# A change to a kernel

A Trainium2 kernel in raw Bass. Each change is traced through the code before it is run; then its result is given, and at the end why.

## The inputs

From the reference program:

~~~python
kernel_name = 'mk_cond_resid_d2_seqx_r4_f5b6bb'
~~~

The reference program's inputs, by name, type and shape:

~~~text
x: float32 [16, 256, 256]
cond_1024: float32 [16, 256]
L0_cond_Wx: float32 [256, 1024]
L0_cond_Wh: float32 [256, 1024]
L0_cond_b: float32 [1024]
L1_cond_base_up: float32 [256, 256]
L1_cond_base_down: float32 [256, 256]
L1_cond_ln_gamma: float32 [256]
L1_cond_ln_beta: float32 [256]
L1_cond_W1: float32 [256, 256]
L1_cond_bias1: float32 [256]
L1_cond_W2: float32 [256, 8192]
L1_cond_bias2: float32 [8192]
~~~

## The kernel

This version passes the check below. Parts that the changes do not touch are left out, as marked.

~~~python
from contextlib import ExitStack
import concourse.bass as bass
from concourse import mybir
F32 = mybir.dt.float32
ALU = mybir.AluOpType
ACT = mybir.ActivationFunctionType
AX = mybir.AxisListType
B, T, D, H = 16, 256, 256, 256
G = 4
P = 128
NQ, NM, C = 4, 2, 32
TB = 8
NBLK = T // TB
RANK = 8
GC = 3 * C
OC = NM * C
ZW = NM * GC + OC
OG = NM
XQ = NQ
XW = G * H // XQ
LN_EPS = 1e-5
QUARTERS = (1, 2, 0, 3)
W_STEPS = 5
EARLY = 3
N_PIECES = 8
PIECES = ((0, 0, 0, 2, 2, 4, 5, 7, 8), (0, 1, 2, 3, 4, 5, 6, 7, 8), (0, 1, 2, 3, 4, 5, 6, 7, 8))
EVACUATE_AT = (1, 3, 5, 7)
N_X = 4
WARM_UP = 4
def lstm_adapter(nc, x, cond, Wx, Wh, b, base_up, base_down, gamma, beta, W1, bias1, W2, bias2, out):
    ctx = ExitStack()
    with ctx:
        def sb(name, shape):
            return ctx.enter_context(nc.sbuf_tensor(name, shape, F32))
        def psum(name):
            return ctx.enter_context(nc.psum_tensor(name, [P, 512], F32))
        def sem(name):
            return ctx.enter_context(nc.semaphore(name))
        ident = sb("ident", [P, P])
        zeros = sb("zeros", [P, P])
        ones = sb("ones", [P, P])
        gelu_0 = sb("gelu_0", [1, 1])
# ... lines 43 to 45 left out
        b_row = sb("b_row", [1, G * H])
        wx = sb("wx", [P, NM, G * H])
        wh = sb("wh", [P, NM, G * H])
        b_all = sb("b_all", [P, G * H])
        down_raw = sb("down_raw", [P, NM, D])
        down = sb("down", [P, NM, D])
        up_raw = sb("up_raw", [P, NM, D])
        up_t = sb("up_t", [P, 2, D])
        a1_t = sb("a1_t", [P, D])
# ... lines 55 to 64 left out
        c_t = sb("c_t", [P, 2, B])
        w1 = sb("w1", [P, 2, D])
        b1_col = sb("b1_col", [P, 2])
        hid_win = sb("hid_win", [P, 2, 3 * B])
        w2_tiles = [sb(f"w2_{n}", [P, 2, D * RANK]) for n in range(3)]
        w2 = {q: w2_tiles[n % 3] for n, q in enumerate(QUARTERS)}
        b2_row = sb("b2_row", [2, 4, D * RANK])
        w_tmp = sb("w_tmp", [P, 2, D])
        x_nat = [sb(f"x_nat{i}", [P, D]) for i in range(2)]
        x_t = [sb(f"x_t{i}", [P, NM, P]) for i in range(N_X)]
        proj = [sb(f"proj{i}", [P, G * H]) for i in range(2)]
        seed = [sb(f"seed{i}", [P, TB, ZW]) for i in range(2)]
        h_first = sb("h_first", [P, NM, B])
        gates = [[sb(f"gates{i}_{m}", [P, 4 * B]) for m in range(NM)] for i in range(2)]
        gate_o = sb("gate_o", [P, NM * B])
        prod = [sb(f"prod{m}", [P, 2 * B]) for m in range(NM)]
        h_t = [sb(f"h_t{i}", [P, NM, TB, 32]) for i in range(2)]
        xp = [sb(f"xp{i}", [P, NM, P]) for i in range(2)]
        xp_early = [sb(f"xp_early{i}", [P, NM, P]) for i in range(EARLY)]
        lanes = range(2)
        u_own = [sb(f"u_own{i}", [P, P]) for i in lanes]
        v_own = [sb(f"v_own{i}", [P, P]) for i in lanes]
        act_t = [sb(f"act_t{i}", [P, 2, P]) for i in lanes]
        y_t = sb("y_t", [P, NM, P])
        y_nat = [[sb(f"y_nat{lane}_{i}", [P, D]) for i in range(2)] for lane in lanes]
        z_bank = [psum(f"z{m}") for m in range(NM)]
        o_bank = psum("z_o")
        aux = psum("aux")
        out_bank = psum("out_bank")
        x_bank = [psum(f"x_bank{i}") for i in range(2)]
        tanc_bank = psum("tanc")
        tanc = [tanc_bank[:, 0:B], o_bank[:, 2 * OC:2 * OC + B]]
        zt = [z_bank[m][:, GC:2 * GC] for m in range(NM)]
        zt_o = o_bank[:, OC:2 * OC]
        mid_bank, up_bank = (aux, x_bank[0]), (out_bank, x_bank[1])
        consts_made = sem("consts_made")
        zeroed = sem("zeroed")
        w_loaded = {n: sem(f"{n}_loaded") for n in
                    ("wx_if", "wx_og", "wh", "b", "down", "up", "ln", "cond", "w1", "b2row")}
        w2_loaded = [sem(f"w2_loaded{q}") for q in range(4)]
        wx_ready, wh_ready = sem("wx_ready"), sem("wh_ready")
# ... lines 106 to 108 left out
        bits_set = sem("bits_set")
        seeds_zeroed = sem("seeds_zeroed")
        h0_psum = sem("h0_psum")
        ln_step, ln_pow = sem("ln_step"), sem("ln_pow")
        cond_t_psum, cond_t_ready = sem("cond_t_psum"), sem("cond_t_ready")
        hidden_psum, hidden_ready = sem("hidden_psum"), sem("hidden_ready")
        up_psum, up_ready = sem("up_psum"), sem("up_ready")
        w_psum, w_copied = sem("w_psum"), sem("w_copied")
        wt_psum, wt_ready = sem("wt_psum"), sem("wt_ready")
        x_loaded = [sem(f"x_loaded{i}") for i in range(2)]
        xt_psum, xt_ready = sem("xt_psum"), sem("xt_ready")
        xz_psum, xz_ready = sem("xz_psum"), sem("xz_ready")
        seed_loaded = [sem(f"seed_loaded{i}") for i in range(2)]
        both = range(NM)
        seeded = [sem(f"seeded{m}") for m in both]
        seeded_o, zo_ready, gate_o_ready = sem("seeded_o"), sem("zo_ready"), sem("gate_o_ready")
        z_ready = [sem(f"z_ready{m}") for m in both]
        gates_ready = [sem(f"gates_ready{m}") for m in both]
        prod_ready = [sem(f"prod_ready{m}") for m in both]
        cell_ready = [sem(f"cell_ready{m}") for m in both]
        tanc_ready = [sem(f"tanc_ready{m}") for m in both]
        turned = [sem(f"turned{m}") for m in both]
        turned_o = sem("turned_o")
        ht_ready = [sem(f"ht_ready{m}") for m in both]
        xp_ready = sem("xp_ready")
        u_psum, u_ready = ([sem(f"{n}{i}") for i in lanes] for n in ("u_psum", "u_ready"))
# ... lines 135 to 140 left out
        def gate_cols(t, gate):
            quadrants = t[:, :].rearrange("p (j n) -> p j n", n=ZW)
            if gate == 2:
                return quadrants[:, :, NM * GC:ZW].rearrange("p j (m c) -> p m j c", c=C)
            place = {0: 0, 1: 1, 3: 2}[gate]
            return quadrants[:, :, 0:NM * GC].rearrange("p j (m g c) -> p g m j c", m=NM, c=C)[:, place]
        class Blk:
            def __init__(self, it, par, shift=0):
                self.k = it * 2 + par + shift
                self.par, self.turn, self.p = self.k % 2, self.k // 2, par
            def plus(self, n):
                return Blk(0, 0, self.k + n)
            def at_least(self, n):
                return self.k >= n
            def exists(self):
                return 0 <= self.k < NBLK
        def schedule(one_block):
            for pair in range(NBLK // 2):
                for par in range(2):
                    one_block(Blk(pair, par), pair < NBLK // 2 - 1)
        class Job:
            def __init__(self, blk, lane):
                self.blk, self.lane = blk, lane
                self.seq = blk.plus(-EARLY) if lane == 0 else blk
                self.xp = xp[blk.par] if lane == 0 else xp_early[blk.k]
        def follower(k):
            return Job(k.plus(-1), 0) if k.at_least(EARLY + 1) else None
        def early(k):
            n = k.k - (NBLK - 2)
            return Job(Blk(0, 0, n), 1) if 0 <= n < EARLY else None
        def deferred(k):
            return k.plus(-1).k < NBLK - 2
        end = Blk(NBLK // 2, 0)
        last, last_early = follower(end), early(end)
        @block.sync
        def _(sp):
            def load_x(f):
                first = f.k * TB
                if f.at_least(2):
                    sp.wait_ge(xt_psum, f.k - 1)
                sp.dma_start(x_nat[f.par][:, :], x[:, first:first + TB, :]).then_inc(x_loaded[f.par], 16)
            def load_seed(f):
                consumed = f.k * TB - TB
                if f.at_least(2):
                    for gone in (*seeded, seeded_o):
                        sp.wait_ge(gone, consumed)
                else:
                    sp.wait_ge(seeds_zeroed, f.k + 1)
                sp.wait_ge(xz_ready, f.k * XQ + XQ)
                for j in range(NQ):
                    sp.dma_start(seed[f.par][32 * j:32 * j + B, :, :], proj[f.par][:, ZW * j:ZW * (j + 1)])\
                      .then_inc(seed_loaded[f.par], 16)
            def store_y(a):
                first = a.blk.k * TB
                sp.wait_ge(y_copied[a.lane], a.seq.k + 1)
                sp.dma_start(out[:, first:first + TB, :], y_nat[a.lane][a.seq.par][:, :])\
                  .then_inc(stored[a.lane][a.seq.par], 16)
            by_half = "(m p) n -> p m n"
            def load_cols(dst, src, lo, src_lo, n, name):
                sp.dma_start(dst[:, :, lo:lo + n], src.rearrange(by_half, m=NM)[:, :, src_lo:src_lo + n])\
                  .then_inc(w_loaded[name], 16)
            w2_q = W2.rearrange("(k p) (q n) -> q p k n", p=P, q=4)
            def load_w2(q):
                sp.dma_start(w2[q][:, :, :], w2_q[q]).then_inc(w2_loaded[q], 16)
            load_x(Blk(0, 0))
            sp.dma_start(b_row[:, :], b.rearrange("(a n) -> a n", a=1)).then_inc(w_loaded["b"], 16)
            load_cols(wx, Wx, 0, 0, 2 * H, "wx_if")
            load_cols(wx, Wx, 2 * H, 2 * H, 2 * H, "wx_og")
            sp.dma_start(c_in[:, :], cond).then_inc(w_loaded["cond"], 16)
            load_cols(wh, Wh, 2 * H, 3 * H, H, "wh")
            load_cols(wh, Wh, 0, 0, 2 * H, "wh")
            load_cols(wh, Wh, 3 * H, 2 * H, H, "wh")
            load_x(Blk(0, 1))
            sp.dma_start(c_gamma[:, :], gamma.partition_broadcast(B)).then_inc(w_loaded["ln"], 16)
            sp.dma_start(c_beta[:, :], beta.partition_broadcast(B)).then_inc(w_loaded["ln"], 16)
            load_seed(Blk(0, 0))
            load_x(Blk(0, 0, 2))
            sp.dma_start(w1[:, :, :], W1.rearrange("(k p) n -> p k n", p=P)).then_inc(w_loaded["w1"], 16)
            sp.dma_start(b1_col[:, :], bias1.rearrange("(k p) -> p k", p=P),
                         allow_slow_non_contiguous=True).then_inc(w_loaded["w1"], 16)
            load_cols(up_raw, base_up, 0, 0, D, "up")
            load_w2(QUARTERS[0])
            load_seed(Blk(0, 1))
            load_cols(down_raw, base_down, 0, 0, D, "down")
            def one_block(k, front):
                if k.plus(3).exists():
                    load_x(k.plus(3))
                if not k.at_least(1):
                    load_w2(QUARTERS[1])
                if front:
                    load_seed(k.plus(2))
                if not k.at_least(1):
                    load_w2(QUARTERS[2])
                if not k.at_least(2) and k.k == 1:
                    sp.wait_ge(w_psum, 1)
                    load_w2(QUARTERS[3])
                done = follower(k.plus(-1))
                if done and done.seq.exists():
                    store_y(done)
                if early(k):
                    store_y(early(k))
            schedule(one_block)
            store_y(follower(Blk(NBLK // 2 - 1, 1)))
            store_y(last_early)
            store_y(last)
            for lane, jobs in enumerate((NBLK - EARLY, EARLY)):
                for i in range(2):
                    sp.wait_ge(stored[lane][i], 16 * ((jobs + 1 - i) // 2))
        @block.scalar
        def _(act):
            act.wait_ge(zeroed, 1)
            act.activation(gelu_0[:, :], zeros[0:1, 0:1], ACT.Gelu)
            def evacuate_x(f):
                act.wait_ge(xt_psum, f.k + 1)
                if f.at_least(N_X):
                    act.wait_ge(xp_ready, (f.k - N_X + 1) * 2)
                act.activation(x_t[f.k % N_X][:, :, :],
                               aux[:, 0:NM * P].rearrange("p (m t) -> p m t", m=NM), ACT.Copy,
                               scale=2.0).then_inc(xt_ready, 1)
            def seed_bank(buf, s, m):
                act.activation(z_bank[m][:, 0:GC], seed[buf][:, s, GC * m:GC * (m + 1)], ACT.Copy)\
                   .then_inc(seeded[m], 1)
            def seed_o(buf, s):
                act.activation(o_bank[:, 0:OC], seed[buf][:, s, NM * GC:ZW], ACT.Copy).then_inc(seeded_o, 1)
            def gelu_mid(a):
                act.wait_ge(mid_psum[a.lane], a.seq.k + 1)
                if a.seq.at_least(1):
                    act.wait_ge(out_psum[a.lane], a.seq.k)
                act.activation(act_t[a.lane][:, :, :],
                               mid_bank[a.lane][:, 0:2 * P].rearrange("p (l t) -> p l t", l=2),
                               ACT.Gelu).then_inc(act_ready[a.lane], 1)
            def copy_y(a):
                act.wait_ge(y_psum[a.lane], a.seq.k + 1)
                if a.seq.at_least(2):
                    act.wait_ge(stored[a.lane][a.seq.par], a.seq.turn * 16)
                act.activation(y_nat[a.lane][a.seq.par][:, :], up_bank[a.lane][:, 0:D], ACT.Copy).then_inc(y_copied[a.lane], 1)
            def make_weights(k, s):
                if k == 0 and s == 3:
                    act.wait_ge(w_loaded["w1"], 32)
                    act.wait_ge(hidden_psum, 1)
                    for i in range(2):
                        act.activation(hid_win[:, i, B:2 * B], aux[:, i * B:(i + 1) * B], ACT.Gelu,
                                       bias=b1_col[:, i:i + 1]).then_inc(hidden_ready, 1)
                if k == 0 and s in (4, 5):
                    act.wait_ge(up_psum, s - 3)
                    act.activation(up_t[:, s - 4, :], out_bank[:, 0:D], ACT.Copy).then_inc(up_ready, 1)
                if 0 <= (k - 1) * TB + s < 4 * W_STEPS and ((k - 1) * TB + s) % W_STEPS == W_STEPS - 1:
                    n = ((k - 1) * TB + s) // W_STEPS
                    q = QUARTERS[n]
                    act.wait_ge(w_psum, n + 1)
                    src = out_bank[:, 0:D]
                    if q == 0:
                        ins = act.activation(a1_t[:, :], src, ACT.Copy)
                    elif q == 1:
                        ins = act.activation(w_tmp[:, 0, :], src, ACT.Copy)
                    elif q == 2:
                        ins = act.activation(w_tmp[:, 1, :], src, ACT.Copy, scale=0.5)
                    else:
                        ins = act.activation(b2_t[:, :], src, ACT.Copy)
                    ins.then_inc(w_copied, 1)
                if k == 2 and s in (2, 6):
                    n = s // 4
                    act.wait_ge(wt_psum, n + 1)
                    act.activation((b1_w, a2_w)[n][:, :, :], aux[:, 0:2 * P].rearrange("p (l t) -> p l t", l=2),
                                   ACT.Copy).then_inc(wt_ready, 1)
            def double_g(t, lo, ready):
                act.activation(t[:, :, lo:lo + H], t[:, :, lo:lo + H], ACT.Copy, scale=2.0).then_inc(ready, 1)
            evacuate_x(Blk(0, 0))
            act.wait_ge(w_loaded["wx_og"], 16)
            double_g(wx, 3 * H, wx_ready)
            evacuate_x(Blk(0, 1))
            act.wait_ge(w_loaded["wh"], 48)
            double_g(wh, 2 * H, wh_ready)
            act.wait_ge(bits_set, 1)
            act.wait_ge(seed_loaded[0], 16 * NQ)
            for m in both:
                seed_bank(0, 0, m)
            seed_o(0, 0)
            def one_block(k, front):
                a, e, done = follower(k), early(k), follower(k.plus(-1))
                for s in range(TB):
                    n = k.k * TB + (s + 1)
                    more = s < TB - 1 or front or k.p == 0
                    ahead, s_next = (k, s + 1) if s < TB - 1 else (k.plus(1), 0)
                    def gates_of(m):
                        act.wait_ge(turned[m], n)
                        act.activation(gates[s % 2][m][:, 0:3 * B].rearrange("p (g b) -> p g b", b=B),
                                       zt[m].rearrange("p (g c) -> p g c", c=C)[:, :, 0:B], ACT.Tanh,
                                       scale=0.25).then_inc(gates_ready[m], 1)
                    def tanh_o():
                        act.wait_ge(turned_o, n)
                        act.activation(gate_o[:, :].rearrange("p (m b) -> p m b", b=B),
                                       zt_o.rearrange("p (m c) -> p m c", c=C)[:, :, 0:B], ACT.Tanh,
                                       scale=0.25).then_inc(gate_o_ready, 1)
                    def tanh_cell(m):
                        act.wait_ge(cell_ready[m], n)
                        act.activation(tanc[m], gates[(s + 1) % 2][m][:, 3 * B:4 * B], ACT.Tanh,
                                       scale=0.5).then_inc(tanc_ready[m], 1)
                    gates_of(0)
                    gates_of(1)
                    tanh_o()
                    tanh_cell(0)
                    if more:
                        act.wait_ge(gates_ready[0], n)
                        seed_bank(ahead.par, s_next, 0)
                    tanh_cell(1)
                    if more:
                        act.wait_ge(gates_ready[1], n)
                        seed_bank(ahead.par, s_next, 1)
                        act.wait_ge(gate_o_ready, n)
                        act.wait_ge(ht_ready[1], n + 1)
                        seed_o(ahead.par, s_next)
                    if s == TB - 2 and (front or k.p == 0):
                        ahead = k.plus(1)
                        act.wait_ge(seed_loaded[ahead.par], (ahead.turn + 1) * (16 * NQ))
                    if s == 0 and not k.at_least(1):
                        evacuate_x(k.plus(2))
                    if not k.at_least(EARLY + 1):
                        make_weights(k.k, s)
                    if s == 2 and e:
                        gelu_mid(e)
                    if s == 3 and a:
                        gelu_mid(a)
                    if s == (4 if deferred(k) else 0) and done and done.seq.exists():
                        copy_y(done)
                    if s == 7 and e:
                        copy_y(e)
                    if s == (6 if a else 7) and k.plus(3).exists():
                        evacuate_x(k.plus(3))
            schedule(one_block)
            copy_y(follower(Blk(NBLK // 2 - 1, 1)))
            gelu_mid(last_early)
            gelu_mid(last)
# ... lines 374 to 376 left out
        def _(pe):
            def transpose_x(f, halves):
                if 0 in halves:
                    pe.wait_ge(x_loaded[f.par], (f.turn + 1) * 16)
                for m in halves:
                    ins = pe.transpose(aux[:, m * P:(m + 1) * P], x_nat[f.par][:, m * P:(m + 1) * P], ident[:, :])
                if 1 in halves:
                    ins.then_inc(xt_psum, 1)
            def project(f, pieces):
                for i in pieces:
                    q, kc = i // 2, i % 2
                    if i == 0:
                        pe.wait_ge(xt_ready, f.k + 1)
                    if kc == 0 and not f.at_least(1):
                        if q == 0:
                            pe.wait_ge(w_loaded["wx_if"], 16)
                        if q == 1:
                            pe.wait_ge(b_ready, 3)
                        if q == 2:
                            pe.wait_ge(w_loaded["wx_og"], 16)
                        if q == 3:
                            pe.wait_ge(wx_ready, 1)
                    if kc == 0 and (f.at_least(1) or q >= 2):
                        pe.wait_ge(xz_ready, f.k * XQ + (q - 1))
                    ins = pe.matmul(x_bank[q % 2][:, 0:XW], x_t[f.k % N_X][:, kc, :], wx[:, kc, q * XW:(q + 1) * XW],
                                    start=(kc == 0), stop=(kc == 1))
                    if kc == 1:
                        ins.then_inc(xz_psum, 1)
            def down_rank(a):
                if a.lane == 0 and a.seq.at_least(1):
                    pe.wait_ge(v_ready[0], a.seq.k)
                pe.wait_ge(wt_ready, 2)
                pe.wait_ge(xp_ready, a.blk.k * 2 + 2)
                for m in both:
                    ins = pe.matmul(mid_bank[a.lane][:, 0:P], a2_w[:, m, :], a.xp[:, m, :],
                                    start=(m == 0), stop=(m == 1))
                ins.then_inc(u_psum[a.lane], 1)
            def down_full(a, parts):
                for i in parts:
# ... lines 416 to 420 left out
                    cols = slice(l * P, (l + 1) * P)
                    lhs, rhs = ((down[:, part, cols], a.xp[:, part, :]) if part < 2 else
                                (b2_t[:, cols], u_own[a.lane][:, :]))
                    ins = pe.matmul(mid_bank[a.lane][:, cols], lhs, rhs, start=(part == 0), stop=(part == 2))
                    if i == 5:
                        ins.then_inc(mid_psum[a.lane], 1)
            def up_rank(a):
                pe.wait_ge(act_ready[a.lane], a.seq.k + 1)
                for l in range(2):
                    ins = pe.matmul(mid_bank[a.lane][:, 0:P], b1_w[:, l, :], act_t[a.lane][:, l, :],
                                    start=(l == 0), stop=(l == 1))
                ins.then_inc(v_psum[a.lane], 1)
# ... lines 433 to 468 left out
            def transpose_y(a, halves):
                if 0 in halves:
                    pe.wait_ge(y_ready[a.lane], a.seq.k + 1)
                for m in halves:
                    ins = pe.transpose(up_bank[a.lane][:, m * P:(m + 1) * P], y_t[:, m, :], ident[:, :])
                if 1 in halves:
                    ins.then_inc(y_psum[a.lane], 1)
            def make_weights(k, s):
# ... lines 477 to 482 left out
                if k == 0 and s == 3:
                    pe.wait_ge(w_loaded["w1"], 32)
                    pe.wait_ge(cond_t_ready, 1)
                    for i in range(2):
# ... lines 487 to 490 left out
                if k == 0 and s in (4, 5):
                    if s == 4:
                        pe.wait_ge(w_loaded["up"], 16)
                    else:
                        pe.wait_ge(up_ready, 1)
# ... lines 496 to 499 left out
                if 0 <= (k - 1) * TB + s < 4 * W_STEPS:
                    n, i = divmod((k - 1) * TB + s, W_STEPS)
                    q = QUARTERS[n]
                    if n == 0 and i == 0:
                        pe.wait_ge(w_loaded["b2row"], 32)
                        pe.wait_ge(window_made, 1)
                        pe.wait_ge(hidden_ready, 2)
# ... lines 507 to 537 left out
            transpose_x(Blk(0, 0), both)
            pe.wait_ge(w_loaded["b"], 16)
            for i, bank in enumerate((out_bank, x_bank[1])):
                pe.matmul(bank[:, :], ones[0:1, :], b_row[0:1, i * 2 * H:(i + 1) * 2 * H],
                          start=True, stop=True).then_inc(b_psum, 1)
            project(Blk(0, 0), range(N_PIECES))
            pe.wait_ge(w_loaded["cond"], 16)
            for m in both:
                ins = pe.transpose(out_bank[:, m * B:(m + 1) * B], c_in[:, m * P:(m + 1) * P], ident[0:B, 0:B])
# ... lines 547 to 550 left out
            def one_block(k, front):
# ... lines 552 to 554 left out
                for s in range(TB):
# ... lines 556 to 563 left out
                    for i, (kc, m) in enumerate(order):
                        if kc not in [other[0] for other in order[:i]]:
                            pe.wait_ge(ht_ready[kc], n)
                        if kc == 0:
                            pe.wait_ge(seeded_o if m == OG else seeded[m], n)
                        gates_of = wh[:, kc, :].rearrange("p (g u) -> p g u", g=G)
                        for j in range(NQ):
                            rows = slice(32 * j, 32 * j + B)
                            if m == OG:
                                dst = o_bank[rows, 0:OC].rearrange("p (m c) -> p m c", m=NM)
                                rhs = gates_of[:, G - 1, :].rearrange("p (m u) -> p m u", m=NM)[:, :, C * j:C * (j + 1)]
                            else:
                                unit = m * P + C * j
                                dst = z_bank[m][rows, 0:GC].rearrange("p (g c) -> p g c", c=C)
                                rhs = gates_of[:, 0:G - 1, unit:unit + C]
                            ins = pe.matmul(dst, h_prev[:, kc, :], rhs, start=False, stop=(kc == 1),
                                            skip_group_check=True)
                        if kc == 1:
                            ins.then_inc(zo_ready if m == OG else z_ready[m], 1)
                    if done and done.seq.exists():
                        if deferred(k) and s in (3, 4):
                            transpose_y(done, (s - 3,))
                    if s == 7 and not front and k.p == 1:
                        pe.wait_ge(v_ready[1], last_early.seq.k)
                        down_rank(last_early)
                    if s in x_steps and k.plus(3).exists():
                        if not k.at_least(1):
                            pe.wait_ge(hidden_ready, 2)
                        if k.at_least(EARLY - 1) and not k.at_least(EARLY):
                            pe.wait_ge(wt_ready, 2)
                        if a and s == x_steps[0]:
                            pe.wait_ge(v_ready[0], a.seq.k + 1)
                        transpose_x(k.plus(3), [m for m in both if x_steps[m] == s])
                    if a:
# ... lines 598 to 605 left out
                        if front and s in (5, 6, 7):
                            up_full(a, range(2 * s - 10, 2 * s - 8))
                        if not front and s >= 5:
                            up_rows(a, (("l0",), ("l1",), ("v", "x0", "x1"))[s - 5], whole=(s == 7))
                    if e:
                        if s == 0:
                            pe.wait_ge(xz_ready, NBLK * XQ)
                            down_rank(e)
                        if s in (1, 2):
# ... lines 615 to 619 left out
                    if front:
                        if not k.at_least(1):
                            if s == 0:
                                transpose_x(f, both)
                            if s < 2:
                                project(Blk(0, 1), range(4 + 2 * s, 6 + 2 * s))
                        project(f, range(pieces[s], pieces[s + 1]))
                    if not k.at_least(EARLY + 1):
                        make_weights(k.k, s)
            schedule(one_block)
            down_full(last_early, range(6))
            down_rank(last)
            up_rank(last_early)
            down_full(last, range(6))
            up_rows(last_early, ("l0", "x0", "x1"))
            up_rank(last)
            up_rows(last_early, ("l1", "v"), whole=True)
            up_rows(last, ("l0", "x0", "x1", "l1", "v"), whole=True)
        @block.vector
        def _(dve):
            def evacuate_projection(f, q):
                dve.wait_ge(xz_psum, f.k * XQ + (q + 1))
                if q == 0 and f.at_least(2):
                    dve.wait_ge(seed_loaded[f.par], f.turn * (16 * NQ))
                units = "p (m j c) -> p m j c"
                dve.tensor_tensor(gate_cols(proj[f.par], q), x_bank[q % 2][:, 0:XW].rearrange(units, m=NM, c=C),
                                  b_all[:, q * XW:(q + 1) * XW].rearrange(units, m=NM, c=C), ALU.add)\
                   .then_inc(xz_ready, 1)
            def mask(bank, dst, done):
                dve.tensor_tensor(dst[:, :].rearrange("p (b t) -> p b t", b=B),
                                  bank[:, 0:P].rearrange("p (b t) -> p b t", b=B),
                                  own_row[:, :].unsqueeze(2).to_broadcast([P, B, TB]), ALU.mult).then_inc(done, 1)
            def mask_u(a):
                dve.wait_ge(u_psum[a.lane], a.seq.k + 1)
                mask(mid_bank[a.lane], u_own[a.lane], u_ready[a.lane])
            def mask_v(a):
                dve.wait_ge(v_psum[a.lane], a.seq.k + 1)
                mask(mid_bank[a.lane], v_own[a.lane], v_ready[a.lane])
            def add_residual(a):
                dve.wait_ge(out_psum[a.lane], a.seq.k + 1)
                dve.tensor_tensor(y_t[:, :, :], a.xp[:, :, :],
                                  up_bank[a.lane][:, 0:NM * P].rearrange("p (m t) -> p m t", m=NM), ALU.add)\
                   .then_inc(y_ready[a.lane], 1)
# ... lines 663 to 671 left out
            dve.wait_ge(b_ready, 3)
            for q in range(XQ):
                evacuate_projection(Blk(0, 0), q)
            dve.wait_ge(h0_psum, 1)
            for m in both:
                dve.tensor_scalar(h_first[:, m, :], out_bank[:, m * B:(m + 1) * B], 2.0, None, ALU.mult)\
                   .then_inc(ht_ready[m], 1)
            dve.wait_ge(w_loaded["cond"], 16)
            dve.reduce_sum(c_stat[:, 0:1], c_in[:, :], AX.X).then_inc(ln_step, 1)
            dve.wait_ge(ln_step, 1)
# ... lines 682 to 690 left out
            for q in range(2):
                evacuate_projection(Blk(0, 1), q)
            dve.wait_ge(consts_made, 2)
            dve.tensor_copy(one_win[:, :].rearrange("p (r b) -> p r b", b=B),
                            ident[0:2, 0:2].unsqueeze(2).to_broadcast([2, 2, B])).then_inc(window_made, 1)
            dve.reduce_sum(own_row[:, :], ident[:, :].rearrange("p (r b) -> p b r", b=B), AX.X).then_inc(zeroed, 1)
            def turn(m, n):
                dve.wait_ge(z_ready[m], n)
                dve.transpose(zt[m], z_bank[m][:, 0:GC]).then_inc(turned[m], 1)
            def turn_o(n):
                dve.wait_ge(zo_ready, n)
                dve.transpose(zt_o, o_bank[:, 0:OC]).then_inc(turned_o, 1)
            def cell_products(s, m, n):
                now = gates[s % 2][m]
                dve.wait_ge(gates_ready[m], n)
                dve.scalar_tensor_tensor(prod[m][:, :], now[:, 0:2 * B], 1.0, now[:, 2 * B:4 * B],
                                         ALU.add, ALU.mult).then_inc(prod_ready[m], 1)
            def new_cell(s, m, n):
                dve.wait_ge(prod_ready[m], n)
                dve.scalar_tensor_tensor(gates[(s + 1) % 2][m][:, 3 * B:4 * B], prod[m][:, B:2 * B], 0.5,
                                         prod[m][:, 0:B], ALU.mult, ALU.add).then_inc(cell_ready[m], 1)
            def new_hidden(k, s, m, n):
                if m == 0:
                    dve.wait_ge(gate_o_ready, n)
                dve.wait_ge(tanc_ready[m], n)
                dve.scalar_tensor_tensor(h_t[k.par][:, m, s, 0:B], gate_o[:, B * m:B * (m + 1)], 1.0, tanc[m],
                                         ALU.add, ALU.mult).then_inc(ht_ready[m], 1)
            def make_weights(k, s):
                if k == 0 and s == 0:
                    dve.wait_ge(ln_pow, 1)
                    dve.wait_ge(w_loaded["ln"], 32)
                    dve.scalar_tensor_tensor(c_sq[:, :], c_mid[:, :], c_stat[:, 4:5], c_gamma[:, :],
                                             ALU.mult, ALU.mult).then_inc(ln_pow, 1)
# ... lines 724 to 730 left out
                if k == 1 and s == 0:
                    dve.wait_ge(w_loaded["down"], 16)
                    dve.tensor_scalar(down[:, :, :], down_raw[:, :, :], 0.5, None, ALU.mult).then_inc(down_ready, 1)
            def one_block(k, front):
                a, e, f, done = follower(k), early(k), k.plus(2), follower(k.plus(-1))
                for s in range(TB):
                    n = k.k * TB + (s + 1)
                    if s == 0 and k.at_least(2):
                        dve.wait_ge(xp_ready, k.k * 2 - 2)
                    turn(0, n)
                    turn(1, n)
                    cell_products(s, 0, n)
                    turn_o(n)
                    new_cell(s, 0, n)
                    cell_products(s, 1, n)
                    new_cell(s, 1, n)
                    new_hidden(k, s, 0, n)
                    new_hidden(k, s, 1, n)
                    if s == 0 and a:
                        mask_u(a)
                    if s == 0 and e:
                        mask_u(e)
                    if s == 3 and e:
                        mask_v(e)
                    if s == 4 and a:
                        mask_v(a)
                    if s == 2 and deferred(k) and done and done.seq.exists():
                        add_residual(done)
                    if not k.at_least(1) and s < 2:
                        evacuate_projection(Blk(0, 1), 2 + s)
                    if front and k.at_least(1) and s in EVACUATE_AT:
                        evacuate_projection(f, EVACUATE_AT.index(s))
                    if not k.at_least(1) and s in (2, 5, 6, 7):
                        evacuate_projection(f, max(0, s - 4))
                    if not k.at_least(EARLY + 1):
                        make_weights(k.k, s)
            schedule(one_block)
# ... lines 768 to 772 left out
        def _(pool):
            pool.memset(ident[:, :], 0.0).then_inc(consts_made, 1)
            pool.wait_ge(consts_made, 1)
            pool.affine_select(out=ident[:, :], in_=ident[:, :], compare_op=ALU.not_equal, fill=1.0, base=0,
                               pattern=[[-1, P]], channel_multiplier=1).then_inc(consts_made, 1)
            pool.memset(neg_half[:, :], -0.5).then_inc(consts_made, 1)
            pool.memset(ones[:, :], 1.0).then_inc(consts_made, 1)
            def add_h(k):
                pool.wait_ge(xt_ready, k.k + 1)
                dst = xp[k.par] if k.at_least(EARLY) else xp_early[k.k]
                if k.at_least(EARLY + 2):
                    pool.wait_ge(y_psum[0], k.k - EARLY - 1)
                for m in both:
                    pool.wait_ge(ht_ready[m], k.k * TB + (TB + 1))
                    tokens = "p (b t) -> p b t"
                    pool.tensor_tensor(dst[:, m, :].rearrange(tokens, b=B),
                                       x_t[k.k % N_X][:, m, :].rearrange(tokens, b=B),
                                       h_t[k.par][:, m, :, 0:B].rearrange("p t b -> p b t"), ALU.add)\
                        .then_inc(xp_ready, 1)
            wide = D * RANK * 4
            b2_flat = b2_row[:, :, :].rearrange("p q n -> p (q n)")
            pool.dma_start(b2_flat[0:1, :], bias2.rearrange("(a n) -> a n", a=1)).then_inc(w_loaded["b2row"], 16)
            pool.dma_start(b2_flat[1:2, 0:wide - 1], bias2[1:wide].rearrange("(a n) -> a n", a=1))\
                .then_inc(w_loaded["b2row"], 16)
            for i in range(2):
                pool.memset(seed[i][:, :, :], 0.0).then_inc(seeds_zeroed, 1)
            pool.wait_ge(ln_step, 6)
            pool.tensor_tensor(c_stat[:, 4:5], c_stat[:, 3:4], neg_half[:, :], ALU.pow).then_inc(ln_pow, 1)
            def one_block(k, front):
                add_h(k)
            schedule(one_block)
_INS = ["x", "cond_1024", "L0_cond_Wx", "L0_cond_Wh", "L0_cond_b", "L1_cond_base_up", "L1_cond_base_down",
        "L1_cond_ln_gamma", "L1_cond_ln_beta", "L1_cond_W1", "L1_cond_bias1", "L1_cond_W2", "L1_cond_bias2"]
def kernel(**inputs):
    import numpy as _np
    import concourse.bacc as _bacc
    from concourse import mybir as _mybir
    from concourse.bass_utils import run_bass_kernel_spmd as _run
    nc = _bacc.Bacc("TRN2", target_bir_lowering=False, num_devices=1)
    arrays, args = {}, []
    for name in _INS:
        a = _np.ascontiguousarray(inputs[name])
        arrays[f"in_{name}"] = a
        args.append(nc.dram_tensor(f"in_{name}", a.shape, _mybir.dt.from_np(a.dtype), kind="ExternalInput").ap())
    args.append(nc.dram_tensor("out_0", (B, T, D), F32, kind="ExternalOutput").ap())
    lstm_adapter(nc, *args)
    r = _run(nc, [arrays], core_ids=[0])
    return r.results[0]["out_0"]
~~~

## The check

Each version is built for the chip and then run in the instruction-level simulator with its race detector on. The run must end, and the outputs must be finite and agree with the reference within bounds. A version can fail by a data race, a semaphore race, a deadlock, NaN or inf, wrong values, a read of memory that it has not written, or a refusal by the build. The simulator fills memory that was never written with NaN and refuses most reads of bytes that still belong to an earlier tile.

## Change 1, to the kernel above

~~~diff
--- before.py
+++ after.py
@@ -27,6 +27,7 @@
 EVACUATE_AT = (1, 3, 5, 7)
 N_X = 4
 WARM_UP = 4
+FIRST = 2
 def lstm_adapter(nc, x, cond, Wx, Wh, b, base_up, base_down, gamma, beta, W1, bias1, W2, bias2, out):
     ctx = ExitStack()
     with ctx:
@@ -74,6 +75,7 @@
         x_t = [sb(f"x_t{i}", [P, NM, P]) for i in range(N_X)]
         proj = [sb(f"proj{i}", [P, G * H]) for i in range(2)]
         seed = [sb(f"seed{i}", [P, TB, ZW]) for i in range(2)]
+        first_seed = sb("first_seed", [P, FIRST, ZW])
         h_first = sb("h_first", [P, NM, B])
         gates = [[sb(f"gates{i}_{m}", [P, 4 * B]) for m in range(NM)] for i in range(2)]
         gate_o = sb("gate_o", [P, NM * B])
@@ -119,6 +121,8 @@
         xt_psum, xt_ready = sem("xt_psum"), sem("xt_ready")
         xz_psum, xz_ready = sem("xz_psum"), sem("xz_ready")
         seed_loaded = [sem(f"seed_loaded{i}") for i in range(2)]
+        first_loaded = [sem(f"first_loaded{t}") for t in range(FIRST)]
+        seed_pool = sem("seed_pool")
         both = range(NM)
         seeded = [sem(f"seeded{m}") for m in both]
         seeded_o, zo_ready, gate_o_ready = sem("seeded_o"), sem("zo_ready"), sem("gate_o_ready")
@@ -172,6 +176,19 @@
             return k.plus(-1).k < NBLK - 2
         end = Blk(NBLK // 2, 0)
         last, last_early = follower(end), early(end)
+        def seeds_in(f, turns):
+            return turns * 16 * NQ - (16 * 2 if f.par == 0 else 0)
+        def load_first_seeds(engine, quadrants):
+            engine.wait_ge(seeds_zeroed, 1)
+            engine.wait_ge(xz_ready, XQ)
+            for t in range(FIRST):
+                for j in quadrants:
+                    engine.dma_start(first_seed[32 * j:32 * j + B, t, :], proj[0][t:P:TB, ZW * j:ZW * (j + 1)])\
+                          .then_inc(first_loaded[t], 16)
+        by_half = "(m p) n -> p m n"
+        def load_cols(engine, dst, src, lo, src_lo, n, name):
+            engine.dma_start(dst[:, :, lo:lo + n], src.rearrange(by_half, m=NM)[:, :, src_lo:src_lo + n])\
+                  .then_inc(w_loaded[name], 16)
         @block.sync
         def _(sp):
             def load_x(f):
@@ -179,15 +196,15 @@
                 if f.at_least(2):
                     sp.wait_ge(xt_psum, f.k - 1)
                 sp.dma_start(x_nat[f.par][:, :], x[:, first:first + TB, :]).then_inc(x_loaded[f.par], 16)
-            def load_seed(f):
+            def load_seed(f, quadrants=range(NQ)):
                 consumed = f.k * TB - TB
                 if f.at_least(2):
                     for gone in (*seeded, seeded_o):
                         sp.wait_ge(gone, consumed)
                 else:
-                    sp.wait_ge(seeds_zeroed, f.k + 1)
+                    sp.wait_ge(seeds_zeroed, f.k + 2)
                 sp.wait_ge(xz_ready, f.k * XQ + XQ)
-                for j in range(NQ):
+                for j in quadrants:
                     sp.dma_start(seed[f.par][32 * j:32 * j + B, :, :], proj[f.par][:, ZW * j:ZW * (j + 1)])\
                       .then_inc(seed_loaded[f.par], 16)
             def store_y(a):
@@ -195,33 +212,30 @@
                 sp.wait_ge(y_copied[a.lane], a.seq.k + 1)
                 sp.dma_start(out[:, first:first + TB, :], y_nat[a.lane][a.seq.par][:, :])\
                   .then_inc(stored[a.lane][a.seq.par], 16)
-            by_half = "(m p) n -> p m n"
-            def load_cols(dst, src, lo, src_lo, n, name):
-                sp.dma_start(dst[:, :, lo:lo + n], src.rearrange(by_half, m=NM)[:, :, src_lo:src_lo + n])\
-                  .then_inc(w_loaded[name], 16)
             w2_q = W2.rearrange("(k p) (q n) -> q p k n", p=P, q=4)
             def load_w2(q):
                 sp.dma_start(w2[q][:, :, :], w2_q[q]).then_inc(w2_loaded[q], 16)
             load_x(Blk(0, 0))
             sp.dma_start(b_row[:, :], b.rearrange("(a n) -> a n", a=1)).then_inc(w_loaded["b"], 16)
-            load_cols(wx, Wx, 0, 0, 2 * H, "wx_if")
-            load_cols(wx, Wx, 2 * H, 2 * H, 2 * H, "wx_og")
+            load_cols(sp, wx, Wx, 0, 0, 2 * H, "wx_if")
+            load_cols(sp, wx, Wx, 2 * H, 2 * H, 2 * H, "wx_og")
             sp.dma_start(c_in[:, :], cond).then_inc(w_loaded["cond"], 16)
-            load_cols(wh, Wh, 2 * H, 3 * H, H, "wh")
-            load_cols(wh, Wh, 0, 0, 2 * H, "wh")
-            load_cols(wh, Wh, 3 * H, 2 * H, H, "wh")
+            load_cols(sp, wh, Wh, 2 * H, 3 * H, H, "wh")
+            load_cols(sp, wh, Wh, 0, 0, 2 * H, "wh")
+            load_cols(sp, wh, Wh, 3 * H, 2 * H, H, "wh")
             load_x(Blk(0, 1))
             sp.dma_start(c_gamma[:, :], gamma.partition_broadcast(B)).then_inc(w_loaded["ln"], 16)
             sp.dma_start(c_beta[:, :], beta.partition_broadcast(B)).then_inc(w_loaded["ln"], 16)
-            load_seed(Blk(0, 0))
             load_x(Blk(0, 0, 2))
+            load_first_seeds(sp, (0, 1))
+            load_seed(Blk(0, 0), (0, 1))
             sp.dma_start(w1[:, :, :], W1.rearrange("(k p) n -> p k n", p=P)).then_inc(w_loaded["w1"], 16)
             sp.dma_start(b1_col[:, :], bias1.rearrange("(k p) -> p k", p=P),
                          allow_slow_non_contiguous=True).then_inc(w_loaded["w1"], 16)
-            load_cols(up_raw, base_up, 0, 0, D, "up")
+            load_cols(sp, up_raw, base_up, 0, 0, D, "up")
             load_w2(QUARTERS[0])
             load_seed(Blk(0, 1))
-            load_cols(down_raw, base_down, 0, 0, D, "down")
+            load_cols(sp, down_raw, base_down, 0, 0, D, "down")
             def one_block(k, front):
                 if k.plus(3).exists():
                     load_x(k.plus(3))
@@ -257,11 +271,11 @@
                 act.activation(x_t[f.k % N_X][:, :, :],
                                aux[:, 0:NM * P].rearrange("p (m t) -> p m t", m=NM), ACT.Copy,
                                scale=2.0).then_inc(xt_ready, 1)
-            def seed_bank(buf, s, m):
-                act.activation(z_bank[m][:, 0:GC], seed[buf][:, s, GC * m:GC * (m + 1)], ACT.Copy)\
+            def seed_bank(src, s, m):
+                act.activation(z_bank[m][:, 0:GC], src[:, s, GC * m:GC * (m + 1)], ACT.Copy)\
                    .then_inc(seeded[m], 1)
-            def seed_o(buf, s):
-                act.activation(o_bank[:, 0:OC], seed[buf][:, s, NM * GC:ZW], ACT.Copy).then_inc(seeded_o, 1)
+            def seed_o(src, s):
+                act.activation(o_bank[:, 0:OC], src[:, s, NM * GC:ZW], ACT.Copy).then_inc(seeded_o, 1)
             def gelu_mid(a):
                 act.wait_ge(mid_psum[a.lane], a.seq.k + 1)
                 if a.seq.at_least(1):
@@ -308,20 +322,23 @@
             evacuate_x(Blk(0, 0))
             act.wait_ge(w_loaded["wx_og"], 16)
             double_g(wx, 3 * H, wx_ready)
-            evacuate_x(Blk(0, 1))
             act.wait_ge(w_loaded["wh"], 48)
             double_g(wh, 2 * H, wh_ready)
+            evacuate_x(Blk(0, 1))
+            load_first_seeds(act, (2, 3))
             act.wait_ge(bits_set, 1)
-            act.wait_ge(seed_loaded[0], 16 * NQ)
+            act.wait_ge(first_loaded[0], 16 * NQ)
             for m in both:
-                seed_bank(0, 0, m)
-            seed_o(0, 0)
+                seed_bank(first_seed, 0, m)
+            seed_o(first_seed, 0)
+            act.wait_ge(first_loaded[1], 16 * NQ)
             def one_block(k, front):
                 a, e, done = follower(k), early(k), follower(k.plus(-1))
                 for s in range(TB):
                     n = k.k * TB + (s + 1)
                     more = s < TB - 1 or front or k.p == 0
                     ahead, s_next = (k, s + 1) if s < TB - 1 else (k.plus(1), 0)
+                    source = seed[ahead.par] if ahead.at_least(1) or s_next >= FIRST else first_seed
                     def gates_of(m):
                         act.wait_ge(turned[m], n)
                         act.activation(gates[s % 2][m][:, 0:3 * B].rearrange("p (g b) -> p g b", b=B),
@@ -340,19 +357,22 @@
                     gates_of(1)
                     tanh_o()
                     tanh_cell(0)
+                    if not k.at_least(1) and s_next == FIRST:
+                        act.wait_ge(seed_loaded[0], seeds_in(k, 1))
+                        act.wait_ge(seed_pool, 16 * 2)
                     if more:
                         act.wait_ge(gates_ready[0], n)
-                        seed_bank(ahead.par, s_next, 0)
+                        seed_bank(source, s_next, 0)
                     tanh_cell(1)
                     if more:
                         act.wait_ge(gates_ready[1], n)
-                        seed_bank(ahead.par, s_next, 1)
+                        seed_bank(source, s_next, 1)
                         act.wait_ge(gate_o_ready, n)
                         act.wait_ge(ht_ready[1], n + 1)
-                        seed_o(ahead.par, s_next)
+                        seed_o(source, s_next)
                     if s == TB - 2 and (front or k.p == 0):
                         ahead = k.plus(1)
-                        act.wait_ge(seed_loaded[ahead.par], (ahead.turn + 1) * (16 * NQ))
+                        act.wait_ge(seed_loaded[ahead.par], seeds_in(ahead, ahead.turn + 1))
                     if s == 0 and not k.at_least(1):
                         evacuate_x(k.plus(2))
                     if not k.at_least(EARLY + 1):
@@ -640,7 +660,7 @@
             def evacuate_projection(f, q):
                 dve.wait_ge(xz_psum, f.k * XQ + (q + 1))
                 if q == 0 and f.at_least(2):
-                    dve.wait_ge(seed_loaded[f.par], f.turn * (16 * NQ))
+                    dve.wait_ge(seed_loaded[f.par], seeds_in(f, f.turn))
                 units = "p (m j c) -> p m j c"
                 dve.tensor_tensor(gate_cols(proj[f.par], q), x_bank[q % 2][:, 0:XW].rearrange(units, m=NM, c=C),
                                   b_all[:, q * XW:(q + 1) * XW].rearrange(units, m=NM, c=C), ALU.add)\
@@ -794,8 +814,14 @@
             pool.dma_start(b2_flat[0:1, :], bias2.rearrange("(a n) -> a n", a=1)).then_inc(w_loaded["b2row"], 16)
             pool.dma_start(b2_flat[1:2, 0:wide - 1], bias2[1:wide].rearrange("(a n) -> a n", a=1))\
                 .then_inc(w_loaded["b2row"], 16)
+            pool.memset(first_seed[:, :, :], 0.0).then_inc(seeds_zeroed, 1)
             for i in range(2):
                 pool.memset(seed[i][:, :, :], 0.0).then_inc(seeds_zeroed, 1)
+            pool.wait_ge(seeds_zeroed, 2)
+            pool.wait_ge(xz_ready, XQ)
+            for j in (2, 3):
+                pool.dma_start(seed[0][32 * j:32 * j + B, :, :], proj[0][:, ZW * j:ZW * (j + 1)])\
+                    .then_inc(seed_pool, 16)
             pool.wait_ge(ln_step, 6)
             pool.tensor_tensor(c_stat[:, 4:5], c_stat[:, 3:4], neg_half[:, :], ALU.pow).then_inc(ln_pow, 1)
             def one_block(k, front):
~~~

### Trace

1. The hunks, in order.
   - `FIRST = 2`; new SBUF `first_seed` [128, 2, 256].
   - New semaphores `first_loaded[0..1]` and `seed_pool`.
   - New helpers `seeds_in` and `load_first_seeds`. `by_half` and `load_cols` move outward and take an engine.
   - `load_seed` takes quadrants, and its zero wait becomes `f.k + 2`.
   - SP order: `load_x` of block 2, then first seeds (0, 1), then `load_seed(Blk(0, 0), (0, 1))`.
   - ACT: `seed_bank`/`seed_o` take a source; `evacuate_x(Blk(0, 1))` moves behind `double_g(wh, ...)`; ACT issues first-seed DMAs for quadrants 2, 3; new waits before the loop and at `s_next == FIRST`; the ahead wait uses `seeds_in`.
   - DVE: the `proj` reuse wait uses `seeds_in`.
   - Pool: memset of `first_seed`, two waits, two DMAs into `seed[0]`.

2. Space and names. `first_seed` takes 2*256*4 = 2048 bytes per partition. The printed tensors come to roughly 175 KiB with a generous allowance for the omitted lines. The Trainium skill's SBUF page gives about 208 KiB usable, so 2 KiB is no concern. Three more semaphores join a list of about a hundred, against the 256 on the core, of which some are reserved. `load_cols` is called only from SP in the printed code, and each call now passes `sp`.

3. Are the first-seed indices right? `x[:, first:first + TB, :]` fills 128 partitions as b*8 + t. `proj[0][t:P:TB, ...]` gives for t=0 partitions 0, 8, ..., 120 and for t=1 1, 9, ..., 121: 16 rows, batch 0 to 15. The destination `first_seed[32 * j:32 * j + B, t, :]` has 16 partitions by 256 columns, and ZW = 2*96 + 64 = 256. Columns 256j to 256j+255 match the old load's. The old destination [16, 8, 256] put row b*8+t at (b, t), so `first_seed[32j+b, t]` equals the old `seed[0][32j+b, t]`. The partition stride is in dim 0, where a DMA takes its partitions, and the access stays inside the tensor. Values agree.

4. Who writes the other rows of `first_seed`? ACT reads all 128 partitions; rows 32j+16 to 32j+31 come only from the memset. The memset is the first `seeds_zeroed` increment, and both DMA issuers wait `seeds_zeroed` ≥ 1. Pool's increments are now 1 for `first_seed`, 2 for `seed[0]`, 3 for `seed[1]`. `load_seed` waits `f.k + 2`: 2 for block 0, 3 for block 1. Pool's own DMAs wait for 2. Each initial DMA follows its buffer's memset.

5. Counts on `first_loaded`. For each t, SP issues j=0,1 and ACT j=2,3: 4*16 = 64 in all, and ACT waits for 16*NQ = 64. The total needs every DMA, so no partial mix can satisfy it. Nothing increments it again. An ACT-issued copy is HWDGE, as SP's is, and legal.

6. Counts on `seed_loaded`. Buffer 0 gets 32 from block 0, then 64 per block: 32, 96, 160. `seeds_in` for parity 0 gives 64*turns - 32 = 32, 96, 160; for parity 1 it gives 64, 128. ACT's ahead wait for block 2 is `seeds_in(ahead, 2)` = 96, right. Block 1 waits 64. DVE for f=2 has turn 1 and waits 32; f=3 waits 64; f=4 waits 96; f=30 has turn 15 and waits 928 = 32 + 14*64, the total through block 28. Later increments cannot meet an earlier wait: block 2's load needs `xz_ready` ≥ 12, which DVE produces after its own wait of 32, and `seeded` ≥ 8, which ACT reaches after its step-1 wait.

7. Can DVE overwrite `proj[0]` while a Pool or first-seed DMA still reads it? DVE's f=2 wait of 32 counts only SP's two long loads; neither `seed_pool` nor `first_loaded` appears in it. The write happens at k=0, s=2, with `max(0, s - 4)` = 0. Before that in the same step DVE has run `turn(0, 3)`, which waits `z_ready[0]` ≥ 3. The third group on PE waits `seeded[0]` for n=3. ACT's third seeding happens in s=1, where s_next = 2 and these precede it:
   `act.wait_ge(seed_loaded[0], seeds_in(k, 1))`
   `act.wait_ge(seed_pool, 16 * 2)`
   Both `first_loaded` waits are earlier still on ACT. So all twelve readers of `proj[0]` have completed before the overwrite, through ACT, PE and DVE.

8. Does ACT read `seed[0]` too soon? For k=0: the prologue uses `first_seed` 0; s=0 gives s_next 1, again `first_seed`; s=1 gives s_next 2, `seed[0]`, after the two waits in step 7; s=7 has `ahead` = block 1 and index 0, so `seed[1]`, after the s=6 wait for 64. `source` is computed before `ahead` is reassigned at `s == TB - 2`. For k ≥ 1 the source is always `seed[ahead.par]`. Index 2 of `first_seed` is never reached.

9. Reuse of `seed[0]` by block 2: SP waits all three `seeded` semaphores ≥ 8, which is the seeding for block 0, step 7. That follows ACT's waits for Pool's DMAs, so the write-after-write between Pool's DMA and SP's later one is ordered too. Pool's and SP's block-0 loads touch different partitions.

10. Start-up waits: can a cycle arise? Pool now waits `xz_ready` ≥ 4 before the `pow`. DVE produces the first four before it reaches the layer-norm sums, and it waits `ln_pow` only in the loop, so Pool passes. ACT waits `xz_ready` ≥ 4 after `evacuate_x(Blk(0, 0))` and `double_g(wx, ...)`, which supply `xt_ready` 1 and `wx_ready` for PE's projection. The moved `evacuate_x(Blk(0, 1))` needs `xt_psum` 2; the old order already required that before `wh_ready`, so PE's second transpose cannot depend on `wh_ready`. The wait for `wh` depends only on SP loads issued without waits. Lines 547 to 550 are left out; the old ACT order bounds what they may need.

11. SP: `load_x` of block 2 waits `xt_psum` ≥ 1, the transpose of block 0, so x_nat[0] is free. That transpose also followed PE's wait on `x_loaded[0]` for 16. First seeds then wait on DVE's four evacuations, which need only wx, b and x loads issued earlier. The w1 and up loads behind them are first needed at k=0, s=3 and s=4. No loop closes.

12. Pool's DMAs: sources `proj[0]` columns 512 to 1023 are complete at `xz_ready` ≥ 4, since every `evacuate_projection` of block 0 has landed. `seed_pool` reaches 2*16 = 32, exactly what ACT awaits; being a separate semaphore, it cannot be met by SP's increments.

13. Weighing: no fault was met. The riskiest access is DVE's rewrite of `proj[0]` under Pool's reads; ACT's `seed_pool` wait ahead of the third seeding orders it, through `z_ready` ≥ 3. The residual doubt lies in the omitted start-up lines. The version is expected to pass.

Verdict before the run: it passes the check (chance of passing: 88 in 100).

### Result

The version passed the check. It also gave the right result on a Trainium2 chip.

## Why change 1 passed

A near version failed with a data race:

~~~text
RaceCondition: Single-core race (core 0)
WRITE(seed0) without proper synchronization with prior op WRITE(seed0) which is Pool instruction #13, but this WRITE is only synchronized with Pool instructions through #9. The current op is SDMA packets on SWDGE queue 0 (qPoolDynamic) engines 0,1,2,3,4,5,6,7,8,9,10,11,12,13,14,15 (#2 on engine 0).
Prior Instruction I-19590 :  PL Memset out=[dt.float32@seed0_set:[[2048, 128], [1, 2048]]] mode=Const constant=0  update:S[seeds_zeroed]++1
[cut]
~~~

From that version to this one (the hunks that bear on the fault; 5 others are left out):

~~~diff
--- before.py
+++ after.py
@@ -814,8 +818,9 @@
             for i in range(2):
                 pool.memset(seed[i][:, :, :], 0.0).then_inc(seeds_zeroed, 1)
+            pool.wait_ge(seeds_zeroed, 2)
             pool.wait_ge(xz_ready, XQ)
             for j in (2, 3):
                 pool.dma_start(seed[0][32 * j:32 * j + B, :, :], proj[0][:, ZW * j:ZW * (j + 1)])\
-                    .then_inc(seed_loaded[0], 16)
+                    .then_inc(seed_pool, 16)
             pool.wait_ge(ln_step, 6)
             pool.tensor_tensor(c_stat[:, 4:5], c_stat[:, 3:4], neg_half[:, :], ALU.pow).then_inc(ln_pow, 1)
~~~

The change lets Pool issue two of the four loads into `seed[0]`, a buffer Pool has just cleared. It could most easily break at that write-after-write: `pool.memset(seed[i][:, :, :], 0.0)` and then a DMA from the same queue over part of those bytes. The line that keeps it right is `pool.wait_ge(seeds_zeroed, 2)`: `first_seed`'s memset gives 1 and `seed[0]`'s gives 2, so the memset has completed before the DMAs are issued.

The near version lacks that line. Its message names the pair: a SWDGE write of `seed0` against the Pool Memset `out=[dt.float32@seed0_set...` that carries `update:S[seeds_zeroed]++1`, Pool instruction #13, while the DMA was synchronized with Pool only through #9. `pool.wait_ge(xz_ready, XQ)` says nothing of that memset. The deciding rule comes from the message: being later on Pool's queue does not order a DMA's write after a memset there; a completion wait does.

The near version's Pool DMAs also incremented `seed_loaded[0]`. This version uses `seed_pool`, with `seeds_in` lowering parity 0 by 32. The cut message does not report on that difference.

The trace in hindsight. Step 4 decided it: "Pool's own DMAs wait for 2", with increments 1, 2, 3 recounted correctly. Steps 5, 6 and 12 recount correctly: 64 per `first_loaded`; 32, 96, 160 for parity 0; 928 for f=30; 32 on `seed_pool`.

Step 7's "all twelve readers" recounts correctly too: eight first-seed DMAs (2 times 4), two SP loads and two Pool loads make twelve. Its "The third group on PE waits `seeded[0]` for n=3" rests partly on the left-out definition of n and `order`. 

Step 2's space estimate rested on omitted lines, as did step 10 for lines 547 to 550; the pass settles that the build fits and no start-up deadlock occurs.

To carry over. When a DMA is issued from the engine that has just memset its destination, check for a wait that covers that memset's completion, or an explicit drain, and recount the semaphore value if another memset was put ahead of it.
